# A change to a kernel

A Trainium2 kernel in raw Bass. Each change is traced through the code before it is run; then its result is given, and at the end why.

## The inputs

From the reference program:

~~~python
kernel_name = 'mk_vit_tower_d1_tok_img1024_r4_f737c2'
~~~

The reference program's inputs, by name, type and shape:

~~~text
x: float32 [16, 3, 256, 256]
L0_tok_scharr: float32 [2, 1, 3, 3]
L0_attn_w_in: float32 [1336, 256]
L0_attn_w_out: float32 [256, 512]
L0_attn_dt_bias: float32 [8]
L0_attn_D: float32 [8]
L0_ffn_shared_w1: float32 [1024, 256]
L0_ffn_shared_w2: float32 [256, 1024]
L0_ffn_experts_w1: float32 [8, 1024, 256]
L0_ffn_experts_w2: float32 [8, 256, 1024]
L0_ffn_gate_w: float32 [8, 256]
~~~

## The kernel

This version passes the check below. Parts that the changes do not touch are left out, as marked.

~~~python
import concourse.bass as bass
from concourse import mybir
from contextlib import ExitStack
import numpy as np
F32, F16, I32 = mybir.dt.float32, mybir.dt.float16, mybir.dt.int32
ACT = mybir.ActivationFunctionType
ALU = mybir.AluOpType
AX = mybir.AxisListType
P = 128
NIMG, W = 16, 256
NT = NIMG * W // P
NTOK = NIMG * W
NH, HD, R, NS = 8, 64, 32, 128
DI = NH * HD
NE, HID = 8, 1024
UNIT = 2 * HID * W // P
KC, HC = W // P, HID // P
NX = (2 * NTOK + NE * (P - 1)) // P
C_BR, C_CR, C_BN, C_CN = 0, 128, 256, 352
C_X, C_Z, C_M = 448, 960, 1472
NM = 3 * NH + R
WI = C_M + NM
K_ID, K_UP, K_UNI, K_S, K_IO, K_TI, K_PH, K_END = 0, 128, 384, 512, 896, 904, 1032, 1160
GRAY = (0.2989, 0.587, 0.114)
MAGIC = 1.5 * 2.0 ** 23
S_U, S_W = 64.0, 256.0
S_OG = 16.0
S_G, S_T = 256.0, 16.0
S_GATED = S_OG * 0.5 / (S_U * S_W)
S_Q = 256.0
S_FX, S_FW, S_FH = 64.0, 1024.0, 256.0
EPS = 1e-5
# ... lines 33 to 40 stand in the diff
        self.areas = [[a, 0] for a in areas]
    def take(self, n, dt):
        cols = n * (1 if dt == F16 else 2)
        cols += cols % 2
        for a in self.areas:
            if a[1] + cols <= a[0].shape[1]:
                v = a[0][:, a[1]:a[1] + cols]
                a[1] += cols
                return v if dt == F16 else v.bitcast(dt)
        raise MemoryError(f"no room for {cols * 2} bytes: {[x[0].shape[1] - x[1] for x in self.areas]}")
def build(nc, x, consts, taps, edge_taps, w_in, w_out, bias_row, d_row, w_gate, w_ffn, out, stop=None, dump=None):
    root = ExitStack()
    with root:
        ff = [root.enter_context(nc.sbuf_tensor(n, [P, (NE + 1) * UNIT], F16)) for n in ("ffn_hi", "ffn_lo")]
        scratch = root.enter_context(nc.sbuf_tensor("scratch", [P, 32000], F16))
        psum = [root.enter_context(nc.psum_tensor(f"bank{i}", [P, 512], F32)) for i in range(8)]
        h_dram = nc.dram_tensor("h_mid", (NTOK, W), F32).ap()
        xd = nc.dram_tensor("x_rows", (NTOK + -(-NX // NIMG) * NIMG * P, W), F32).ap()
        yd = nc.dram_tensor("y_rows", (NX * P, W), F32).ap()
        keep = Arena([scratch[:, 0:2600]])
        ident = keep.take(P, F32)
        logits = keep.take(NT * NE, F32)
        gate1, gate2 = keep.take(NT, F32), keep.take(NT, F32)
        slots = [keep.take(NT, I32) for _ in range(2)]
        yslots = [keep.take(NT, I32) for _ in range(2)]
        tile_expert = keep.take(NX, I32)
        iota_e = keep.take(NE, F32)
        tri = keep.take(P, F16)
        ones = keep.take(P, F16)
        rest = scratch[:, 2600:32000]
        mix = Arena([rest] + [f[:, NEARLY * UNIT:(NE + 1) * UNIT] for f in ff])
        m = dict(
            h_dram=h_dram, xd=xd, yd=yd, ident=ident, logits=logits, gates=(gate1, gate2), slots=slots,
            yslots=yslots, tile_expert=tile_expert, iota_e=iota_e, tri=tri, ones=ones, ff=ff, psum=psum, rest=rest)
        mixer_memory(mix, m)
        setup_block(nc, m, consts, taps, edge_taps, w_in, w_out, bias_row, d_row, w_gate)
        if stop == "setup":
            return
        mixer_block(nc, m, x, w_ffn)
        if stop == "mixer":
            return
        expert_block(nc, m, consts, w_ffn, out)
# ... lines 83 to 134 left out
def setup_block(nc, m, consts, taps, edge_taps, w_in, w_out, bias_row, d_row, w_gate):
    with ExitStack() as ctx:
        sem = lambda n: ctx.enter_context(nc.semaphore(n))
# ... lines 138 to 178 left out
        def _(dve):
# ... lines 180 to 194 left out
            for ch in range(2):
                for dx in range(3):
                    for dy in range(3):
# ... lines 198 to 201 left out
                        else:
                            dve.wait_ge(s_band, n)
                            nc.vector.scalar_tensor_tensor(bandf[:, ch, dx, :], shift, tap, bandf[:, ch, dx, :],
                                                           ALU.mult, ALU.add).then_inc(s_band, 1)
# ... lines 206 to 235 left out
def mixer_block(nc, m, x, w_ffn):
    with ExitStack() as ctx:
        sem = lambda n: ctx.enter_context(nc.semaphore(n))
# ... lines 239 to 263 left out
        s_cb, s_dec, s_mask, s_sc, s_mt, s_y = (sem(n) for n in (
# ... lines 265 to 275 left out
        def wait(eng, s, v):
            if not isinstance(v, int) or v > 0:
                eng.wait_ge(s, v)
# ... lines 279 to 283 left out
        def program(eng, pieces):
            def step(s, p):
                for name in ORDER:
                    if name not in pieces:
                        continue
                    ahead = {"A": 2, "B": 1, "C": 0, "D": -1}[STAGE.get(name, "B")]
                    if isinstance(s, int) and not 0 <= s + ahead < NIMG:
                        continue
                    pieces[name](s + ahead, (p + ahead) % 2)
            for s in range(-2, 3):
                step(s, s % 2)
            with eng.Fori(1, NIMG // 2 - 2) as j:
                step(2 * j + 1, 1)
                step(2 * j + 2, 0)
            for s in range(NIMG - 3, NIMG + 1):
                step(s, s % 2)
# ... lines 300 to 302 left out
        def _(sp):
            n_fill = -(-NX // NIMG)
            fill = m["xd"][NTOK:NTOK + NIMG * n_fill * P, :].rearrange("(n p) w -> p n w", p=P)
            def image(b):
                sp.dma_start(m["ximg"].rearrange("p c m w -> p (c m) w"),
                             x[bass.ds(b * 768, 768), :].rearrange("(n p) w -> p n w", p=P)).then_inc(s_x, 16)
            def slice_(b):
                sp.dma_start(m["stage"], w_ffn[:, bass.ds(b * n_stage, n_stage)]).then_inc(s_wst, 16)
            def grey(b, p):
# ... lines 312 to 314 left out
                for mt, row in ((0, 0), (1, P - 1)):
                    for q in range(3):
                        src = m["grey"][q % 2][row:row + 1, 1 - mt, 0:W]
                        win = bass.AP(src.tensor, src.offset, [list(src.ap[0]), [1, 3], [1, W]])
                        sp.dma_start(m["halo"][32 * q:32 * q + 3, mt, :], win).then_inc(s_halo, 16)
                if not (isinstance(b, int) and b + 1 >= NIMG):
                    image(b + 1)
            def w(b, p):
                wait(sp, s_w2, b + 1)
                alone(sp)
                if not (isinstance(b, int) and b + 1 >= NIMG):
# ... lines 326 to 332 left out
            def t3(b, p):
                sp.dma_start(fill[:, bass.ds(b * n_fill, n_fill), :],
# ... lines 335 to 337 left out
                row = lambda d: d[bass.ds(b * 2 * P, 2 * P), :].rearrange("(m p) w -> p m w", p=P)
# ... lines 339 to 347 left out
        def _(act):
# ... lines 349 to 370 left out
            def w(b, p):
                act.wait_ge(s_wst, 16 * (b + 1))
                A(m["ff"][0][:, bass.ds(b * n_stage, n_stage)], m["stage"], ACT.Copy, scale=S_FW).then_inc(s_w1, 1)
# ... lines 374 to 439 left out
        def _(pool):
            g = nc.gpsimd
            def rstd(mv, rs, s_in, s_mid, s_out, b):
                pool.wait_ge(s_in, b + 1)
                alone(pool)
                g.tensor_scalar(rs, mv[:, :, 1:2], EPS, None, ALU.add).then_inc(s_mid, 1)
                pool.wait_ge(s_mid, b + 1)
                g.tensor_tensor(rs, rs, m["halfs"].rearrange("p (m o) -> p m o", m=2), ALU.pow).then_inc(s_out, 1)
# ... lines 448 to 451 left out
            def xg(b, p):
                pool.wait_ge(s_gam, b + 1)
                wait(pool, s_y, NH * (b - 1))
# ... lines 455 to 475 left out
            def pair(j):
                def k(b, p):
                    for i in range(2):
# ... lines 479 to 482 left out
                        g.affine_select(out=v, in_=v, compare_op=ALU.is_ge, fill=0.0, base=0,
# ... lines 484 to 489 left out
        def _(dve):
            v = nc.vector
            STT, TS, TT = v.scalar_tensor_tensor, v.tensor_scalar, v.tensor_tensor
# ... lines 493 to 502 left out
            def normed(src, dst, mv, rs, s_r, s_out, b):
                dve.wait_ge(s_r, b + 1)
                for mt in range(2):
                    TS(dst[:, mt, :], src[:, mt, :], mv[:, mt, 0:1], rs[:, mt, :], ALU.subtract,
                       ALU.mult).then_inc(s_out, 1)
            nw = lambda s, b: dve.wait_ge(s, b + 1)
            inv = 1.0 / (S_U * S_W)
            def grey(b, p):
                nw(s_g0, b)
                STT(m["greyf"], m["ximg"][:, 1], GRAY[1], m["greyf"], ALU.mult, ALU.add).then_inc(s_g1, 1)
                nw(s_g1, b)
                STT(m["greyf"], m["ximg"][:, 2], GRAY[2], m["greyf"], ALU.mult, ALU.add).then_inc(s_grey, 1)
                nw(s_yh, b)
                STT(m["grey"][1][:, :, 1:W + 1], m["greyf"], S_G, m["grey"][0][:, :, 1:W + 1], ALU.mult,
                    ALU.subtract).then_inc(s_yl, 1)
            def ln1(b, p):
                for mt in range(2):
                    dve.wait_ge(s_abs, 2 * b + mt + 1)
                    TT(m["absb"][:, mt, 0], m["absb"][:, mt, 0], m["absb"][:, mt, 1], ALU.add).then_inc(s_edge, 1)
# ... lines 522 to 526 left out
            def uT(b, p):
                nw(s_uh, b)
                STT(m["uT"][1], R2[:, :].rearrange("p (k t) -> p k t", k=KC), S_U, m["uT"][0], ALU.mult,
                    ALU.subtract).then_inc(s_ul, 1)
            def w(b, p):
                nw(s_w1, b)
                at = bass.ds(b * n_stage, n_stage)
                STT(m["ff"][1][:, at], m["stage"], S_FW, m["ff"][0][:, at], ALU.mult, ALU.subtract).then_inc(s_w2, 1)
            def pa(b, p):
# ... lines 536 to 538 left out
                STT(m["mi"], R3[:, 384:384 + 2 * NM].rearrange("p (m n) -> p m n", m=2), inv,
                    m["bias_row"].rearrange("p (o n) -> p o n", o=1).to_broadcast([P, 2, NM]),
                    ALU.mult, ALU.add).then_inc(s_mi, 1)
                nw(s_mi, b)
                nw(s_ln, b)
                STT(m["sp"], m["mi"][:, :, 0:2 * NH], 0.0, m["ln"], ALU.max, ALU.add).then_inc(s_sp, 1)
                nw(s_sp, b)
                dt = m["sp"][:, :, 0:NH]
                STT(m["pd"], m["sp"][:, :, NH:2 * NH], 1e-4, dt, ALU.max, ALU.mult).then_inc(s_pd, 1)
            def pb(b, p):
# ... lines 549 to 560 left out
                STT(m["pc"][p][1], m["pd"], S_Q, m["pc"][p][0], ALU.mult, ALU.subtract).then_inc(s_pl, 1)
                nw(s_tt, b)
                TS(m["tr"], m["ttr"], 0.5, 0.5, ALU.mult, ALU.add).then_inc(s_tr, 1)
# ... lines 564 to 572 left out
            def pc(b, p):
                nw(s_qh, b)
                STT(m["qs"][1], m["qf"], S_Q / 2, m["qs"][0], ALU.mult, ALU.subtract).then_inc(s_ql, 1)
# ... lines 576 to 581 left out
            def z(mt):
                def piece(b, p):
                    dve.wait_ge(s_tz, 2 * b + mt + 1)
                    wait(dve, s_og, 2 * (b - 1))
                    STT(m["sz"][p][:, mt], m["tz"], 1.0, R2[:, :], ALU.add, ALU.mult).then_inc(s_sz, 1)
                return piece
            def cg(b, p):
# ... lines 589 to 592 left out
                STT(m["g0"][p][1], R3[:, 0:384], 1.0, m["g0"][p][0], ALU.mult, ALU.subtract).then_inc(s_gl, 1)
            def th(b, p):
# ... lines 595 to 598 left out
                for i, bk in ((0, R0), (1, R1)):
                    TS(t3[:, i], bk[:, :], MAGIC * S_Q, -MAGIC * S_Q, ALU.add, ALU.add).then_inc(s_rnd, 1)
# ... lines 601 to 609 left out
            def xi(b, p):
                dve.wait_ge(s_xb, 2 * b + 2)
                dve.wait_ge(s_xg, 2 * b + 2)
                TT(m["xin"][p], m["xin"][p], m["xprev"], ALU.add).then_inc(s_xin, 1)
            def pair(j):
                def k(b, p):
                    for i in range(2):
# ... lines 617 to 619 left out
                        wait(dve, s_y, n - 1)
                        TT(m["mt"][i], G[i][:, 0:384], m["dec"][i], ALU.mult).then_inc(s_mt, 1)
                return k
            def half(b, p, hh):
                cols = slice(hh * W, (hh + 1) * W)
                dve.wait_ge(s_y, NH * b + 4 * hh + 4)
# ... lines 626 to 629 left out
                TT(m["og"][:, :, cols], y, m["xs"][p][:, :, cols], ALU.add).then_inc(s_yd, 1)
                dve.wait_ge(s_yd, 2 * b + hh + 1)
                TT(m["og"][:, :, cols], m["og"][:, :, cols], m["sz"][p][:, :, cols], ALU.mult).then_inc(s_og, 1)
            def t1(b, p):
                for mt in range(2):
                    dve.wait_ge(s_oh, 2 * b + mt + 1)
                    STT(m["ogT"][1][:, mt], (YB, CB)[mt][:, :].rearrange("p (c t) -> p c t", c=4), S_GATED,
                        m["ogT"][0][:, mt], ALU.mult, ALU.subtract).then_inc(s_ol, 1)
            def t2(b, p):
# ... lines 639 to 641 left out
                STT(m["hout"], R3[:, :].rearrange("p (m w) -> p m w", m=2), 1.0 / (S_OG * S_W), m["h0"][p],
                    ALU.mult, ALU.add).then_inc(s_h, 1)
# ... lines 644 to 649 left out
            def lg(b, p):
                dve.wait_ge(s_lg, b + 1)
                v.tensor_copy(m["logits"][:, bass.ds(b * 2 * NE, 2 * NE)], R1[:, 0:2 * NE]).then_inc(s_lgc, 1)
# ... lines 653 to 656 left out
        def _(pe):
            mm = nc.tensor.matmul
            wi, wo, uT = m["wi"], m["wo"], m["uT"]
            def conv(b, p):
# ... lines 661 to 663 left out
                if isinstance(b, int) and b == 1:
# ... lines 665 to 745 left out
            def score_y(b, p, hd):
# ... lines 747 to 753 left out
                mm(o1, mt_[:, W:384], xin[:, 1, :], start=False, stop=True, skip_group_check=True).then_inc(s_y, 1)
            def pair(j):
                def k(b, p):
                    pc, cum = m["pc"][p], m["cum_t"]
                    if j == 0:
# ... lines 759 to 763 left out
                        pe.wait_ge(s_abs, min(2 * b + 4, 2 * NIMG) if isinstance(b, int) else 2 * b + 4)
# ... lines 765 to 805 left out
            def t2(b, p):
                ahead = min(b + 2, NIMG) if isinstance(b, int) else b + 2
# ... lines 808 to 815 left out
            def t3(b, p):
                pe.wait_ge(s_xn, 2 * b + 2)
                pe.wait_ge(s_bncn, min(b + 3, NIMG) if isinstance(b, int) else b + 3)
                if isinstance(b, int) and b + 3 > NIMG:
# ... lines 820 to 835 left out
def route_memory(a, m):
    e3 = lambda ap: ap.rearrange("p (t e) -> p t e", e=NE)
    rt = {n: e3(a.take(NT * NE, F32)) for n in ("eq", "cand", "l2", "hot1", "hot2", "tot", "incl", "pos")}
    rt["L"] = e3(m["logits"])
    rt["chosen"] = a.take(NT * NE, F16)
    rt.update({n: a.take(NT, F32) for n in ("m1", "m2", "i1", "i2", "gap", "egap", "den", "slot1", "slot2", "ones32")})
    rt.update({n: a.take(NE, F32) for n in ("n_tiles", "ends", "off")})
    rt["tile_no"], rt["n_past"] = a.take(NX, F32), a.take(NX, F32)
    rt["past"] = a.take(NX * NE, F32).rearrange("p (t e) -> p t e", e=NE)
    rt["count"] = 0
    return rt
def _col(ap):
    return ap.rearrange("p (t o) -> p t o", o=1).to_broadcast([P, NT, NE])
# ... lines 849 to 854 left out
def argmax(nc, dve, rt, m, s_step, src, best, where, hot):
# ... lines 856 to 858 left out
    chain(dve, rt, s_step, v.scalar_tensor_tensor(rt["cand"], rt["eq"], -float(NE), _row(m["iota_e"]).to_broadcast([P, NT, NE]),
                                                  ALU.mult, ALU.add))
    chain(dve, rt, s_step, v.tensor_reduce(where, rt["cand"], AX.X, ALU.min))
    chain(dve, rt, s_step, v.tensor_tensor(hot, rt["cand"], _col(where), ALU.is_equal))
def route_first(nc, dve, rt, m, s_step):
    argmax(nc, dve, rt, m, s_step, rt["L"], rt["m1"], rt["i1"], rt["hot1"])
    chain(dve, rt, s_step, nc.vector.scalar_tensor_tensor(rt["l2"], rt["hot1"], -1e30, rt["L"], ALU.mult, ALU.add))
def route_second(nc, dve, rt, m, s_step, s_diff, s_chosen):
    v = nc.vector
    argmax(nc, dve, rt, m, s_step, rt["l2"], rt["m2"], rt["i2"], rt["hot2"])
    v.tensor_tensor(rt["gap"], rt["m2"], rt["m1"], ALU.subtract).then_inc(s_diff, 1)
    v.tensor_tensor(rt["chosen"].rearrange("p (t e) -> p t e", e=NE), rt["hot1"], rt["hot2"], ALU.add).then_inc(s_chosen, 1)
    chain(dve, rt, s_step, v.memset(rt["ones32"], 1.0))
def route_gates(nc, dve, rt, m, s_step, s_exp):
    v = nc.vector
    g1, g2 = m["gates"]
    dve.wait_ge(s_exp, 1)
    chain(dve, rt, s_step, v.tensor_scalar(rt["den"], rt["egap"], 1.0, None, ALU.add))
    chain(dve, rt, s_step, v.reciprocal(g1, rt["den"]))
    chain(dve, rt, s_step, v.tensor_tensor(g2, rt["egap"], g1, ALU.mult))
def route_ranks(nc, dve, rt, m, s_step, s_sums, PRE, TOT):
    v = nc.vector
    psum3 = lambda bank: bank[:, 0:NT * NE].rearrange("p (t e) -> p t e", e=NE)
    dve.wait_ge(s_sums, 1)
    chain(dve, rt, s_step, v.tensor_copy(rt["tot"], psum3(TOT)))
    for e in range(NE):
        last = v.tensor_tensor_scan(rt["incl"][:, :, e], rt["ones32"], rt["tot"][:, :, e], 0.0, ALU.mult, ALU.add)
    chain(dve, rt, s_step, last)
    chain(dve, rt, s_step, v.tensor_tensor(rt["pos"], rt["incl"], rt["tot"], ALU.subtract))
    chain(dve, rt, s_step, v.tensor_tensor(rt["pos"], psum3(PRE), rt["pos"], ALU.add))
def route_offsets(nc, dve, rt, m, s_step):
    v = nc.vector
    chain(dve, rt, s_step, v.tensor_scalar(rt["n_tiles"], rt["incl"][:, NT - 1, :], 1.0 / P, (P - 1) / (2.0 * P), ALU.mult,
                                           ALU.add))
    chain(dve, rt, s_step, v.tensor_scalar(rt["n_tiles"], rt["n_tiles"], MAGIC, -MAGIC, ALU.add, ALU.add))
    chain(dve, rt, s_step, v.tensor_tensor_scan(rt["ends"], rt["ones32"][:, 0:NE], rt["n_tiles"], 0.0, ALU.mult, ALU.add))
    chain(dve, rt, s_step, v.tensor_tensor(rt["off"], rt["ends"], rt["n_tiles"], ALU.subtract))
    chain(dve, rt, s_step, v.scalar_tensor_tensor(rt["pos"], _row(rt["off"]).to_broadcast([P, NT, NE]), float(P), rt["pos"],
                                                  ALU.mult, ALU.add))
def route_slots(nc, dve, rt, m, s_step, s_slots):
    v = nc.vector
    for i, hot in enumerate((rt["hot1"], rt["hot2"])):
        slot = rt[f"slot{i + 1}"]
        chain(dve, rt, s_step, v.tensor_tensor(rt["cand"], hot, rt["pos"], ALU.mult))
        chain(dve, rt, s_step, v.tensor_reduce(slot, rt["cand"], AX.X, ALU.add))
        chain(dve, rt, s_step, v.tensor_copy(m["yslots"][i], slot))
        chain(dve, rt, s_step, v.tensor_scalar(slot, slot, float(NTOK), None, ALU.add))
        last = v.tensor_copy(m["slots"][i], slot)
        if i == 0:
            chain(dve, rt, s_step, last)
    last.then_inc(s_slots, 1)
def route_table(nc, dve, rt, m, s_step, s_ti, s_table):
    v = nc.vector
    dve.wait_ge(s_ti, 16)
    chain(dve, rt, s_step, v.tensor_tensor(rt["past"], rt["tile_no"].rearrange("p (t o) -> p t o", o=1).to_broadcast([P, NX, NE]),
                                           _row(rt["ends"]).to_broadcast([P, NX, NE]), ALU.is_ge))
    chain(dve, rt, s_step, v.tensor_reduce(rt["n_past"], rt["past"], AX.X, ALU.add))
    chain(dve, rt, s_step, v.tensor_scalar(rt["n_past"], rt["n_past"], NE - 1.0, None, ALU.min))
    chain(dve, rt, s_step, v.tensor_scalar(rt["n_past"], rt["n_past"], float(UNIT), float(UNIT), ALU.mult, ALU.add))
    v.tensor_copy(m["tile_expert"][:, 0:NX], rt["n_past"]).then_inc(s_table, 1)
def expert_block(nc, m, consts, w_ffn, out):
    with ExitStack() as ctx:
        sem = lambda n: ctx.enter_context(nc.semaphore(n))
        n_all = NT + NX
        S1, S2 = NFIRST, NFIRST + NX
        n_w = NRES * UNIT // NSPLIT
        s_x = [sem(f"x_tile_in{r}") for r in range(4)]
        s_hb = [sem(f"h_tile_in_then_base_stored{r}") for r in range(4)]
        s_xsc = [sem(f"x_to_scatter_in{r}") for r in range(RSC)]
        s_scat = [sem(f"x_scattered{r}") for r in range(RSC)]
        s_base = [sem(f"base_in{r}") for r in range(RG)]
        s_wst = [sem(f"late_weights_in{r}") for r in range(2)]
        s_ys = [sem(f"y_stored{r}") for r in range(2)]
        s_g = [sem(f"rows_in{r}") for r in range(RG)]
        s_tx, s_xh, s_xl = sem("xT_psum"), sem("xT_hi"), sem("xT_lo")
        s_l1, s_silu = sem("hidden_psum"), sem("hidden_silu")
        s_th, s_hh, s_hl = sem("hiddenT_psum"), sem("hiddenT_hi"), sem("hiddenT_lo")
        s_l2, s_y = sem("y_psum"), sem("y_sbuf")
        s_wh, s_wl = sem("late_hi"), sem("late_lo")
        s_c1, s_c2 = sem("first_added"), sem("second_added")
        s_out = [sem(f"out_stored{r}") for r in range(RG)]
        s_ti, s_step, s_diff, s_exp, s_chosen, s_sums, s_slots, s_table = (sem(n) for n in (
            "tile_numbers_in", "route_step", "logit_gap", "gap_exp", "chosen", "rank_sums", "slots_known", "table_known"))
        s_on = sem("ffn_waits_parted")
        a = Arena([m["rest"]])
        xt = [a.take(W, F32) for _ in range(4)]
        xT = [[a.take(W, F16).rearrange("p (k t) -> p k t", k=KC) for _ in range(2)] for _ in range(2)]
        hs = [a.take(512, F32) for _ in range(2)]
        hT = [[a.take(HID, F16).rearrange("p (c t) -> p c t", c=HC) for _ in range(2)] for _ in range(2)]
        ysb = [a.take(W, F32) for _ in range(2)]
        hb = [a.take(W, F32) for _ in range(4)]
# ... lines 950 to 955 stand in the diff
        H, TX, Y, HT = m["psum"][0:2], m["psum"][2], m["psum"][3], m["psum"][4:6]
        PRE, TOT = m["psum"][6], m["psum"][7]
        ff = m["ff"]
        late0 = NEARLY * UNIT
        inv1, inv2 = 1.0 / (S_FX * S_FW), 1.0 / (S_FH * S_FW)
        def wait(eng, s, v):
            if not isinstance(v, int) or v > 0:
# ... lines 963 to 968 stand in the diff
            a, b = max(1, -(-lo // 4)), hi // 4
            for i in range(lo, min(4 * a, hi)):
                step(i, i % 4)
            if b > a:
                with eng.Fori(a, b) as j:
                    for r in range(4):
                        step(4 * j + r, r)
            for i in range(max(4 * b, 4 * a), hi):
                step(i, i % 4)
        block = ctx.enter_context(nc.Block(name="experts"))
        @block.sync
        def _(sp):
            def load(i, r, row):
                wait(sp, s_tx, i - 3)
                if not isinstance(i, int):
# ... lines 984 to 990 stand in the diff
                sp.wait_ge(s_y, (t if t < NFIRST else t + NX) + 1)
                sp.dma_start(m["h_dram"][t * P:(t + 1) * P, :], hb[t % 4]).then_inc(s_hb[t % 4], 16)
            def slice_(k):
                if k >= 2:
                    sp.wait_ge(s_wl, k - 1)
                at = late0 + k * n_w
                sp.dma_start(stage[k % 2], w_ffn[:, at:at + n_w]).then_inc(s_wst[k % 2], 16)
            def to_scatter(t):
                if t >= RSC:
                    sp.wait_ge(s_scat[t % RSC], 32 * (t // RSC))
                sp.dma_start(xsc[t % RSC], m["xd"][t * P:(t + 1) * P, :]).then_inc(s_xsc[t % RSC], 16)
            def sorted_(i, r):
                load(i, r, i * P + (NTOK - S1 * P))
                wait(sp, s_y, i - 2)
                alone(sp)
                sp.dma_start(m["yd"][bass.ds((i - 3 - S1) * P, P), :], ysb[(r + 1) % 2]).then_inc(s_ys[(r + 1) % 2], 16)
            load(0, 0, 0)
            h_tile(0, 0, 0)
            slice_(0)
            for i in range(1, 4):
                load(i, i, i * P)
                h_tile(i, i, i)
            slice_(1)
            sp.dma_start(rt["tile_no"], consts[:, K_TI:K_TI + NX]).then_inc(s_ti, 16)
            for t in range(RSC):
                to_scatter(t)
            t_sc, k = RSC, 2
            for i in range(4, S1):
                load(i, i % 4, i * P)
                base_store(i - 4)
                h_tile(i, i % 4, i)
# ... lines 1022 to 1028 stand in the diff
            while k < NSPLIT:
                slice_(k)
                k += 1
            for t in range(t_sc, NT):
                to_scatter(t)
            for r_ in range(RSC):
                sp.wait_ge(s_scat[r_], 32 * (NT // RSC))
            for i in range(S1, S1 + 4):
                load(i, i % 4, (i - S1) * P + NTOK)
                base_store(i - 4)
                h_tile(i, i % 4, i)
            sp.wait_ge(s_y, S1 + 1)
            sp.dma_start(m["yd"][0:P, :], ysb[S1 % 2]).then_inc(s_ys[S1 % 2], 16)
            tiles(sp, sorted_, S1 + 4, S2)
            for i in range(S2, S2 + 3):
                load(i, i % 4, (i - NX) * P)
                sp.wait_ge(s_y, i - 2)
                sp.dma_start(m["yd"][(i - 3 - S1) * P:(i - 2 - S1) * P, :], ysb[(i - 3) % 2]).then_inc(s_ys[(i - 3) % 2], 16)
# ... lines 1047 to 1058 stand in the diff
            pool.wait_ge(s_slots, 1)
            for t in range(NT):
                pool.wait_ge(s_xsc[t % RSC], 16 * (t // RSC + 1))
                for k in range(2):
                    pool.indirect_dma_start(m["xd"], ix(m["slots"][k], t), xsc[t % RSC], None).then_inc(s_scat[t % RSC], 16)
            for r_ in range(2):
                pool.wait_ge(s_ys[r_], 16 * ((NX + 1 - r_) // 2))
            pool.wait_ge(s_wl, NSPLIT)
            pool.wait_ge(s_table, 1)
            for r_ in range(RSC):
                pool.wait_ge(s_scat[r_], 32 * (NT // RSC))
# ... lines 1070 to 1076 stand in the diff
        def _(act):
            A = nc.scalar.activation
            def x_hi(i, r):
                wait(act, s_tx, i + 1)
                A(xT[r % 2][0], TX[:, 0:W].rearrange("p (k t) -> p k t", k=KC), ACT.Copy, scale=S_FX).then_inc(s_xh, 1)
            def step(i, r):
                for n in range(2):
                    wait(act, s_l1, 2 * i + n + 1)
                    wait(act, s_th, 2 * i + n - 1 if isinstance(i, int) else 2 * i + (n - 1))
                    A(hs[n], H[n][:, :], ACT.Silu, scale=inv1).then_inc(s_silu, 1)
                if not isinstance(i, int) or i + 1 < n_all:
                    x_hi(i + 1, (r + 1) % 4)
                for n in range(2):
                    wait(act, s_th, 2 * i + n + 1)
                    wait(act, s_l2, i - 1)
                    A(hT[r % 2][0][:, 4 * n:4 * n + 4, :], HT[n][:, :].rearrange("p (c t) -> p c t", c=4), ACT.Copy,
                      scale=S_FH).then_inc(s_hh, 1)
            def splitting(i, r):
                step(i, r)
                k = i - 2
                wait(act, s_wst[r % 2], 8 * uses(k, r, 2))
                A(ff[0][:, bass.ds(k * n_w + late0, n_w)], stage[r % 2], ACT.Copy, scale=S_FW).then_inc(s_wh, 1)
            def base_load(t, slot):
                wait(act, s_hb[slot], 8 * uses(t, slot, 4))
                alone(act)
                act.dma_start(base[slot], m["h_dram"][bass.ds(t * P, P), :]).then_inc(s_base[slot], 16)
# ... lines 1103 to 1115 stand in the diff
            act.wait_ge(s_diff, 1)
            A(rt["egap"], rt["gap"], ACT.Exp).then_inc(s_exp, 1)
            tiles(act, splitting, 2, S1)
            tiles(act, step, S1, C0)
            act.wait_ge(s_wl, NSPLIT)
            act.wait_ge(s_table, 1)
            for r_ in range(RSC):
                act.wait_ge(s_scat[r_], 32 * (NT // RSC))
# ... lines 1124 to 1131 stand in the diff
        @block.vector
        def _(dve):
            v = nc.vector
            STT = v.scalar_tensor_tensor
            def x_lo(i, r):
                wait(dve, s_xh, i + 1)
                STT(xT[r % 2][1], TX[:, 0:W].rearrange("p (k t) -> p k t", k=KC), S_FX, xT[r % 2][0], ALU.mult,
                    ALU.subtract).then_inc(s_xl, 1)
            def h_lo(i, r):
                for n in range(2):
                    wait(dve, s_hh, 2 * i + n + 1)
                    c = slice(4 * n, 4 * n + 4)
# ... lines 1144 to 1150 stand in the diff
                wait(dve, s_l2, i + 1)
                wait(dve, s_ys[r % 2], 8 * uses(i - 2 - S1, r, 2))
                v.tensor_scalar(ysb[r % 2], Y[:, 0:W], inv2, None, ALU.mult).then_inc(s_y, 1)
            def split(i, r):
                k = i - 2
                wait(dve, s_wh, k + 1)
                at = bass.ds(k * n_w + late0, n_w)
                STT(ff[1][:, at], stage[r % 2], S_FW, ff[0][:, at], ALU.mult, ALU.subtract).then_inc(s_wl, 1)
            def splitting(i, r):
                x_lo(i + 1, (r + 1) % 4)
                y_shared(i - 1, i - 1, (r + 3) % 4)
                h_lo(i, r)
                split(i, r)
            def sorted_(i, r):
# ... lines 1165 to 1216 stand in the diff
                if isinstance(i, int) and not S1 <= i < S2:
                    return 0
                return pe.value_load(m["tile_expert"][0:1, bass.ds(i - S1, 1)], min_val=0, max_val=NE * UNIT)
            def tx(i, r):
                wait(pe, s_x[r], 4 * uses(i, r, 4))
                wait(pe, s_xl, i)
                for k in range(KC):
                    last = nc.tensor.transpose(TX[:, k * P:(k + 1) * P], xt[r][:, k * P:(k + 1) * P], m["ident"])
                last.then_inc(s_tx, 1)
            def l1(i, r, u):
                wait(pe, s_xl, i + 1)
                for n in range(2):
                    wait(pe, s_silu, 2 * i + n - 1 if isinstance(i, int) else 2 * i + (n - 1))
                    for k in range(KC):
                        w = [f[:, bass.ds(u + (k * HID + n * 512), 512)] for f in ff]
                        last = split3(nc.tensor, H[n][:, :], [t[:, k, :] for t in xT[r % 2]], w, k == 0, k == KC - 1)
                    last.then_inc(s_l1, 1)
            def l2(i, r, u):
                wait(pe, s_hl, 2 * i + 2)
                wait(pe, s_y, i)
                for c in range(HC):
                    w = [f[:, bass.ds(u + (KC * HID + c * W), W)] for f in ff]
                    last = split3(nc.tensor, Y[:, 0:W], [t[:, c, :] for t in hT[r % 2]], w, c == 0, c == HC - 1)
                last.then_inc(s_l2, 1)
            def th(i, r):
                for n in range(2):
                    wait(pe, s_silu, 2 * i + n + 1)
                    wait(pe, s_hl, 2 * i + n - 1 if isinstance(i, int) else 2 * i + (n - 1))
                    for c in range(4):
                        last = nc.tensor.transpose(HT[n][:, c * P:(c + 1) * P], hs[n][:, c * P:(c + 1) * P], m["ident"])
                    last.then_inc(s_th, 1)
            def shared(i, r):
                l1(i, r, 0)
                if not isinstance(i, int) or i + 1 < n_all:
                    tx(i + 1, (r + 1) % 4)
                if not isinstance(i, int) or i > 0:
                    l2(i - 1, (r + 3) % 4, 0)
                th(i, r)
            def sorted_(i, r):
                l1(i, r, unit_of(i))
                tx(i + 1, (r + 1) % 4)
# ... lines 1258 to 1269 stand in the diff
            tiles(pe, sorted_, S1 + 1, S2)
            sorted_(S2, S2 % 4)
            tiles(pe, shared, S2 + 1, n_all)
            l2(n_all - 1, (n_all - 1) % 4, 0)
def _constants():
    c = np.zeros((P, K_END), np.float32)
    i = np.arange(P)
    c[i, K_ID + i] = 1
    c[:, K_UP:K_UP + P] = i[:, None] <= i[None, :]
    c[:, K_UP + P:K_UP + W] = 1
    c[:, K_UNI:K_UNI + P] = i[:, None] < i[None, :]
    for dy in range(3):
        c[:, K_S + dy * P:K_S + (dy + 1) * P] = (i[:, None] == i[None, :] + dy - 1)
    c[:, K_IO:K_IO + NE] = np.arange(NE)
    c[:, K_TI:K_TI + P] = np.arange(P)
    c[:, K_PH:K_PH + P] = np.where((i // R) % 2 == 0, 0.25 * S_Q, 0.0)
    return c
def kernel(x, L0_tok_scharr, L0_attn_w_in, L0_attn_w_out, L0_attn_dt_bias, L0_attn_D, L0_ffn_shared_w1,
           L0_ffn_shared_w2, L0_ffn_experts_w1, L0_ffn_experts_w2, L0_ffn_gate_w):
    import concourse.bacc as _bacc
    from concourse.bass_utils import run_bass_kernel_spmd as _run
    asc = np.ascontiguousarray
    chunks = lambda wt: wt.reshape(-1, P, wt.shape[1]).transpose(1, 0, 2).reshape(P, -1)
    wi = np.asarray(L0_attn_w_in).T
    z, xx, B, C, dt, dA, tr, ang = np.split(wi, np.cumsum([DI, DI, NS, NS, NH, NH, NH]), axis=1)
    cols = [B[:, :R]] * 4 + [C[:, :R]] * 4 + [B[:, R:], C[:, R:], xx, z, dt, dA, tr, ang]
    w1 = [L0_ffn_shared_w1, *np.asarray(L0_ffn_experts_w1)]
    w2 = [L0_ffn_shared_w2, *np.asarray(L0_ffn_experts_w2)]
    ffn = []
    for a, b in zip(w1, w2):
        ffn += [chunks(np.asarray(a).T), chunks(np.asarray(b).T)]
    zeros = np.zeros(NM - NH, np.float32)
    arrays = {
        "x": asc(np.asarray(x).reshape(-1, W)),
        "consts": _constants(),
        "taps": asc(np.asarray(L0_tok_scharr).reshape(-1)),
        "edge_taps": asc(np.asarray(L0_tok_scharr)[:, 0, [2, 0], :].transpose(2, 1, 0).reshape(3, 4)),
        "w_in": asc(chunks(np.concatenate(cols, axis=1))),
        "w_out": asc(chunks(np.asarray(L0_attn_w_out).T)),
        "bias_row": asc(np.concatenate([np.asarray(L0_attn_dt_bias), zeros])),
        "d_row": asc(np.asarray(L0_attn_D)),
# ... lines 1311 to 1320 left out
~~~

## The check

Each version is built for the chip and then run in the instruction-level simulator with its race detector on. The run must end, and the outputs must be finite and agree with the reference within bounds. A version can fail by a data race, a semaphore race, a deadlock, NaN or inf, wrong values, a read of memory that it has not written, or a refusal by the build. The simulator fills memory that was never written with NaN and refuses most reads of bytes that still belong to an earlier tile.

## Change 1, to the kernel above

~~~diff
--- before.py
+++ after.py
@@ -33,8 +33,9 @@
 TWO_PI = 6.2831845
 NRES = 5
 NFIRST, NSPLIT = 18, 16
-C0 = NFIRST + NX + 2
+C0 = NFIRST + NX + 1
 RSC, RG = 4, 4
+NBASE = 22
 NEARLY = 1 + NE - NRES
 class Arena:
     def __init__(self, areas):
@@ -950,6 +951,7 @@
         used = a.areas[0][1]
         late = Arena([m["rest"][:, used:]])
         base, rows1, rows2 = ([late.take(W, F32) for _ in range(RG)] for _ in range(3))
+        total = [late.take(W, F32) for _ in range(RG)]
         stage = [a.take(n_w, F32) for _ in range(2)]
         xsc = [a.take(W, F32) for _ in range(RSC)]
         rt = route_memory(a, m)
@@ -963,6 +965,11 @@
                 eng.wait_ge(s, v)
         def alone(eng):
             eng.sem_inc(s_on, 1)
+        def sums_at(i):
+            if i == n_all - 1:
+                return range(NT - 2, NT)
+            return [t for t in range(3 * (i - C0), 3 * (i - C0) + 3) if t <= i - NX - 1] if 2 * i <= 3 * C0 - NX - 3 else \
+                range(i - NX - 1, i - NX)
         def uses(i, r, n):
             return i + (n - r % n)
         def tiles(eng, step, lo, hi):
@@ -984,7 +991,7 @@
                     alone(sp)
                 sp.dma_start(xt[r], m["xd"][bass.ds(row, P), :]).then_inc(s_x[r], 16)
             def h_tile(u, r, t):
-                if u >= 4:
+                if 4 <= u < NBASE + 4:
                     sp.wait_ge(s_hb[r], 32 * (u // 4))
                 sp.dma_start(hb[r], m["h_dram"][t * P:(t + 1) * P, :]).then_inc(s_hb[r], 16)
             def base_store(t):
@@ -1022,7 +1029,7 @@
                 if k < NSPLIT:
                     slice_(k)
                     k += 1
-                for _ in range(3 if i >= 9 else 0):
+                for _ in range(3 if i >= 5 else 0):
                     if t_sc < NT:
                         to_scatter(t_sc)
                         t_sc += 1
@@ -1047,12 +1054,11 @@
             for t in range(NFIRST + 3, NT):
                 load(t + NX, (t + NX) % 4, t * P)
                 if t >= NFIRST + 4:
-                    base_store(t - 4)
+                    if t - 4 < NBASE:
+                        base_store(t - 4)
+                    else:
+                        sp.wait_ge(s_c1, t - 3)
                     h_tile(t, t % 4, t)
-            for t in range(NT - 4, NT):
-                base_store(t)
-            for r_ in range(4):
-                sp.wait_ge(s_hb[r_], 32 * (NT // 4))
         @block.gpsimd
         def _(pool):
             ix = lambda ap, t: bass.IndirectOffsetOnAxis(ap=ap[:, t:t + 1], axis=0)
@@ -1070,7 +1076,6 @@
             for t in range(NT):
                 if t >= RG:
                     pool.wait_ge(s_c2, t - RG + 1)
-                    pool.wait_ge(s_out[t % RG], 16 * (t // RG))
                 for rows, k in ((rows1, 0), (rows2, 1)):
                     pool.indirect_dma_start(rows[t % RG], None, m["yd"], ix(m["yslots"][k], t)).then_inc(s_g[t % RG], 16)
         @block.scalar
@@ -1103,13 +1108,13 @@
             def out_store(t, slot):
                 wait(act, s_c2, t + 1)
                 alone(act)
-                act.dma_start(out[bass.ds(t * P, P), :], rows2[slot]).then_inc(s_out[slot], 16)
-                if not isinstance(t, int) or t + RG < NT:
+                act.dma_start(out[bass.ds(t * P, P), :], total[slot]).then_inc(s_out[slot], 16)
+                if not isinstance(t, int) or t + RG < NBASE:
                     base_load(t + RG, slot)
             def storing(i, r):
                 step(i, r)
-                for q in range(2):
-                    out_store(2 * (i - C0 - 1) + q, (2 * ((r - C0 - 1) % 4) + q) % RG)
+                for q in range(3):
+                    out_store(3 * (i - C0 - 1) + q, (3 * ((r - C0 - 1) % 4) + q) % RG)
             x_hi(0, 0)
             step(0, 0)
             step(1, 1)
@@ -1124,8 +1129,13 @@
             for t in range(RG):
                 base_load(t, t)
             step(C0, C0 % 4)
-            tiles(act, storing, C0 + 1, n_all)
-            for t in range(2 * (n_all - C0 - 1), NT):
+            n3 = C0 + (NBASE - RG) // 3
+            tiles(act, storing, C0 + 1, n3 + 1)
+            for i in range(n3 + 1, n_all):
+                step(i, i % 4)
+                for t in sums_at(i - 1):
+                    out_store(t, t % RG)
+            for t in sums_at(n_all - 1):
                 out_store(t, t % RG)
             for r_ in range(RG):
                 act.wait_ge(s_out[r_], 16 * (NT // RG))
@@ -1144,7 +1154,8 @@
                     STT(hT[r % 2][1][:, c, :], HT[n][:, :].rearrange("p (c t) -> p c t", c=4), S_FH, hT[r % 2][0][:, c, :],
                         ALU.mult, ALU.subtract).then_inc(s_hl, 1)
             def y_shared(i, t, r):
-                wait(dve, s_hb[r], 8 * uses(t, r, 4) - 16)
+                kept = 16 * len(range(NBASE + (r - NBASE) % 4, t, 4)) if isinstance(t, int) else 0
+                wait(dve, s_hb[r], 8 * uses(t, r, 4) - (16 + kept))
                 wait(dve, s_l2, i + 1)
                 STT(hb[r], Y[:, 0:W], inv2, hb[r], ALU.mult, ALU.add).then_inc(s_y, 1)
             def y_sorted(i, r):
@@ -1165,52 +1176,62 @@
                 x_lo(i + 1, (r + 1) % 4)
                 y_sorted(i - 1, (r + 3) % 4)
                 h_lo(i, r)
-            def combine(t, slot):
+            def combine(t, slot, own):
                 g1, g2 = (g[:, bass.ds(t, 1)] for g in m["gates"])
                 wait(dve, s_g[slot], 32 // RG * (t + (RG - slot)))
+                STT(rows1[slot], rows1[slot], g1, own, ALU.mult, ALU.add).then_inc(s_c1, 1)
+                wait(dve, s_c1, t + 1)
+                wait(dve, s_out[slot], 16 // RG * (t + (-slot)))
+                STT(total[slot], rows2[slot], g2, rows1[slot], ALU.mult, ALU.add).then_inc(s_c2, 1)
+            def combine_stored(t, slot):
                 wait(dve, s_base[slot], 16 // RG * (t + (RG - slot)))
-                STT(rows1[slot], rows1[slot], g1, base[slot], ALU.mult, ALU.add).then_inc(s_c1, 1)
-                wait(dve, s_c1, t + 1)
-                STT(rows2[slot], rows2[slot], g2, rows1[slot], ALU.mult, ALU.add).then_inc(s_c2, 1)
+                combine(t, slot, base[slot])
             def ending(i, r):
                 x_lo(i + 1, (r + 1) % 4)
                 y_shared(i - 1, i - (NX + 1), (r - 1 - NX) % 4)
                 h_lo(i, r)
             def combining(i, r):
                 ending(i, r)
-                for q in range(2):
-                    combine(2 * (i - C0) + q, (2 * ((r - C0) % 4) + q) % RG)
+                for q in range(3):
+                    combine_stored(3 * (i - C0) + q, (3 * ((r - C0) % 4) + q) % RG)
             x_lo(0, 0)
+            route_first(nc, dve, rt, m, s_step)
             x_lo(1, 1)
             h_lo(0, 0)
-            route_first(nc, dve, rt, m, s_step)
+            route_second(nc, dve, rt, m, s_step, s_diff, s_chosen)
             x_lo(2, 2)
             y_shared(0, 0, 0)
             h_lo(1, 1)
-            route_second(nc, dve, rt, m, s_step, s_diff, s_chosen)
-            splitting(2, 2)
+            route_ranks(nc, dve, rt, m, s_step, s_sums, PRE, TOT)
+            x_lo(3, 3)
+            y_shared(1, 1, 1)
+            h_lo(2, 2)
+            route_offsets(nc, dve, rt, m, s_step)
+            route_slots(nc, dve, rt, m, s_step, s_slots)
+            split(2, 2)
+            splitting(3, 3)
             route_gates(nc, dve, rt, m, s_step, s_exp)
-            route_ranks(nc, dve, rt, m, s_step, s_sums, PRE, TOT)
-            splitting(3, 3)
-            route_offsets(nc, dve, rt, m, s_step)
             splitting(4, 0)
-            route_slots(nc, dve, rt, m, s_step, s_slots)
-            splitting(5, 1)
             route_table(nc, dve, rt, m, s_step, s_ti, s_table)
-            tiles(dve, splitting, 6, S1)
+            tiles(dve, splitting, 5, S1)
             x_lo(S1 + 1, (S1 + 1) % 4)
             y_shared(S1 - 1, S1 - 1, (S1 - 1) % 4)
             h_lo(S1, S1 % 4)
             tiles(dve, sorted_, S1 + 1, S2 + 1)
-            ending(S2 + 1, (S2 + 1) % 4)
-            tiles(dve, combining, C0, n_all - 1)
-            i = n_all - 1
-            y_shared(i - 1, i - 1 - NX, (i - 1 - NX) % 4)
-            h_lo(i, i % 4)
-            for t in range(2 * (i - C0), NT - 1):
-                combine(t, t % RG)
-            y_shared(i, NT - 1, (NT - 1) % 4)
-            combine(NT - 1, (NT - 1) % RG)
+            tiles(dve, combining, C0, C0 + NBASE // 3)
+            for i in range(C0 + NBASE // 3, n_all):
+                if i + 1 < n_all:
+                    x_lo(i + 1, (i + 1) % 4)
+                y_shared(i - 1, i - 1 - NX, (i - 1 - NX) % 4)
+                h_lo(i, i % 4)
+                for t in sums_at(i):
+                    if t == NT - 1:
+                        y_shared(i, t, t % 4)
+                    if t < NBASE:
+                        combine_stored(t, t % RG)
+                    else:
+                        dve.wait_ge(s_y, t + NX + 1)
+                        combine(t, t % RG, hb[t % 4])
         @block.tensor
         def _(pe):
             def unit_of(i):
@@ -1258,12 +1279,12 @@
                 l2(i - 1, (r + 3) % 4, unit_of(i - 1))
                 th(i, r)
             tx(0, 0)
-            for i in range(3):
-                shared(i, i)
+            shared(0, 0)
+            shared(1, 1)
             pe.wait_ge(s_chosen, 1)
             nc.tensor.matmul(PRE[:, 0:NT * NE], m["tri"], rt["chosen"], start=True, stop=True)
             nc.tensor.matmul(TOT[:, 0:NT * NE], m["ones"], rt["chosen"], start=True, stop=True).then_inc(s_sums, 1)
-            tiles(pe, shared, 3, S1)
+            tiles(pe, shared, 2, S1)
             pe.wait_ge(s_table, 1)
             pe.wait_ge(s_wl, NSPLIT)
             sorted_(S1, S1 % 4)
~~~

### Trace

1. The hunks in order.
- Constants: `C0` drops by one, and `NBASE = 22` is new.
- `total`: four F32 tiles in the `late` arena.
- `sums_at(i)`: a schedule of combined tiles per step.
- `h_tile`: the `s_hb` wait is limited to `4 <= u < NBASE + 4`.
- Sync loop over early tiles: scatter loads start at i >= 5.
- Sync tail: `base_store(t - 4)` only below NBASE, otherwise `sp.wait_ge(s_c1, t - 3)`. The last four stores and the final `s_hb` waits go.
- Pool: the `s_out` wait before gathers goes.
- Scalar: stores come from `total`, three per step, with base loads only below NBASE. A new tail loop follows.
- Vector: `y_shared` gets `kept`, `combine` takes `own` and writes `total`, routing pieces move earlier, and a new tail loop is added.
- Tensor: rank matmuls move to after `shared(1, 1)`.

2. Numbers. NTOK = 4096 and NT = 32. NX = (8192 + 1016) // 128 = 71. S1 = 18, S2 = 89, n_all = 103, C0 = 90. A late shared tile t is computed as step t + 71.

3. `sums_at`: the bound is 2i <= 270 - 74 = 196, so i <= 98 takes three tiles. i=90 gives 0..2, i=97 gives 21..23 and i=98 gives 24..26 (limit 26). i=99, 100 and 101 give 27, 28 and 29, and i=102 gives 30, 31. Every tile appears once. The Vector loop `tiles(dve, combining, C0, C0 + NBASE // 3)` covers 90..96, hence tiles 0..20; the Python tail starts at 97 with tile 21.

4. Space and overlay of `total`. The arena `rest` has 29400 F16 columns. `xt` 2048, `xT` 1024, `hs` 2048, `hT` 4096, `ysb` 1024 and `hb` 2048 give 12288 used. `late` has 17112 columns and now takes 8192, so it fits. `total` is at offsets 6144..8191 after `used`. `stage` ends at 5120 (n_w = 1280) and `xsc` at 7168, so `total` covers the last two `xsc` tiles and the `eq` and `cand` routing tiles. The scatters that read `xsc` are complete before any gather, because Pool waits `s_scat[r_], 32 * (NT // RSC)`, and `combine` waits `s_g` before writing `total`. The routing readers of `eq` and `cand` are Vector operations ended by `s_table`, which Pool also awaits. Closed.

5. Is the removed Pool wait on `s_out` needed? Gathers write `rows1` and `rows2`, while stores now read `total`. The last reader of both rows for tile t-4 is the STT that increments `s_c2`, and `pool.wait_ge(s_c2, t - RG + 1)` covers it. Rewriting `total[slot]` waits `16 // RG * (t + (-slot))`: t=4 needs 16 and t=31, slot 3, needs 112, which is seven stores. Closed.

6. Do the `s_hb` counts agree? Slot 2 has stored tiles 2, 6, 10, 14, 18, giving 160. Loading 22 gives 176, and `y_shared` waits 8*24 - 16 = 176. Tile 26 has kept = 16 and waits 224 - 32 = 192, which is loads 22 and 26. Tile 30 waits 256 - 48 = 208. Slot 0, tile 28: 256 - 32 = 224 = 192 + 16 + 16. `h_tile(25)` waits 192, the full rounds of tiles 1..21 in slot 1. Counts agree.

7. Scalar side. n3 = 96, so `storing` runs 91..96 and stores tiles 0..17, loading bases 4..21. Can combining tile 8 at i=92 get its base? It comes with `out_store(4, ...)`, in the Scalar's i=92 trip after `step(92)`, and that step needs from Vector only `x_lo(92)` and `h_lo(91)`, both earlier. Closed. The tail stores `sums_at(96)` = 18..20 at i=97 and finishes with 30, 31.

8. Moved routing. Vector reaches `route_ranks` after `h_lo(1, 1)`. Tensor's `shared(1, 1)` needs `s_xl` 2 and, in its `th`, `s_hl` 2, both issued before that point, and `route_second` precedes it too. `s_sums` therefore arrives. `route_slots` precedes `split(2, 2)`, so Sync's `to_scatter` at i=5 can be released through `s_slots` without needing a later load. `route_gates` waits `s_exp`, which Scalar issues after `step(1, 1)` from `s_diff`. Closed.

9. The new Sync wait. The Sync tail runs:
`load(t + NX, (t + NX) % 4, t * P)`, then for t - 4 >= 22 `sp.wait_ge(s_c1, t - 3)`, then `h_tile(t, t % 4, t)`.
- t=25: load(96), base_store(21), h_tile(25).
- t=26: load(97), wait `s_c1` >= 23, h_tile(26).
- t=27: load(98), wait `s_c1` >= 24.
As protection of `hb[2]` the wait is right: count 23 means tile 22 has been added, and its operand was `hb[2]`. The question is whether the 23rd increment can happen before load(98), which stands behind this wait.

10. `s_c1` is incremented once per `combine`, in tile order. By step 3 the loop through i=96 performs tiles 0..20, so `s_c1` = 21. Tiles 21 and 22 belong to Vector trip i=97. That trip begins `x_lo(i + 1, (i + 1) % 4)`, i.e. `x_lo(98, 2)`, before any combine.
- `x_lo(98)` waits `s_xh` >= 99.
- That increment is `x_hi(98)` inside Scalar `step(97)`, which waits `s_tx` >= 99.
- That is Tensor's `tx(98)` inside `shared(97)`, which waits `s_x[2]`, 4 * uses(98, 2, 4) = 400.
- Slot 2 receives loads 2, 6, ..., 98: 25 loads, 400 in all. Without load(98) it stops at 384.
- load(98) is issued by Sync only at t=27, after `s_c1` >= 23.

11. Could another instruction break the loop? The three loads before the tail are 89, 90, 91 (`range(S2, S2 + 3)`), and the tail starts at t=21 with load(92), so load(98) has no earlier issue. No other printed instruction increments `s_c1`. Vector is at 21 when it blocks and Sync needs 23. The cycle is Sync → `s_c1` → Vector → `s_xh` → Scalar → `s_tx` → Tensor → `s_x[2]` → Sync, independent of DMA timing. The Trainium skill's page on debugging hangs names an unsatisfiable set of semaphore waits as a usual cause of a hang.

12. Remaining place: `dve.wait_ge(s_y, t + NX + 1)` before the unstored combine. For t=22 it needs 94; by i=97 Vector has issued y for step 96, count 97. Satisfiable. Tile 31 has its `y_shared(102, 31, 3)` just before, count 103. No second fault.

13. Weighing. Memory, counts and moved routing close; the circular wait at Vector trip 97 is certain on every schedule and comes before any output from tile 21 on. The forecast is a deadlock, with Sync held at `s_c1` >= 23 and Vector at `s_xh` >= 99.

Verdict before the run: it deadlocks (chance of passing: 3 in 100).

### Result

The version deadlocked.

~~~text
DeadlockException: Deadlock detected!
simulate(): machine quiescent with 7 timeline(s) still parked — deadlock:
  Core 0: DVE waits for ACT, ACT waits for PE, PE waits for SP, SP waits for DVE.
  The program has branches, so an instruction said to be still to come may never run.
  Core 0: DVE is stuck at I-7935 (TensorScalarPtr, kernel.py:1148): xT_hi (Sem230) is 98 and must be >= 99. ACT I-7161 (Activation, kernel.py:1086) would add 1, but ACT is stuck at it; 4 more instructions would add to it.
  Core 0: ACT is stuck at I-7161 (Activation, kernel.py:1086): xT_psum (Sem229) is 98 and must be >= 99. PE I-10145 (Matmult, kernel.py:1245) adds 1 on each pass of its loop, and PE is stuck in that loop at I-10216; 5 more instructions would add to it.
  Core 0: PE is stuck at I-10216 (EventSemaphore, just before kernel.py:1245): x_tile_in2 (Sem203) is 384 and must be >= 400. SP I-6037 (DMACopy, kernel.py:992) would add 16, but comes 1 instruction after I-6035, where SP is stuck; 1 more instruction would add to it.
  Core 0: SP is stuck at I-6035 (DMACopy, kernel.py:996): first_added (Sem241) is 21 and must be >= 23. DVE I-7945 (TensorScalarPtr, kernel.py:1182) would add 1, but comes 6 instructions after I-7935, where DVE is stuck; 10 more instructions would add to it.
  Core 0: PL is stuck at I-6464 (RegisterMove, just before kernel.py:1080): second_added (Sem242) is 21 and must be >= 22. DVE I-7948 (TensorScalarPtr, kernel.py:1185) would add 1, but comes 8 instructions after I-7935, where DVE is stuck; 10 more instructions would add to it.
~~~

## Trying a fix

Steps 9 to 11 of the trace found this: SP waits for `first_added` 23 at 21, ahead of load(98), whose 16 would lift `x_tile_in2` from 384 to 400. The repair tried here issues each x load one step earlier, so load(98) comes before the `s_c1` wait for 23, and that wait stays to protect `hb`.

~~~diff
--- before.py
+++ after.py
@@ -1052,6 +1052,8 @@
                 sp.wait_ge(s_y, i - 2)
                 sp.dma_start(m["yd"][(i - 3 - S1) * P:(i - 2 - S1) * P, :], ysb[(i - 3) % 2]).then_inc(s_ys[(i - 3) % 2], 16)
+            load(NFIRST + 3 + NX, (NFIRST + 3 + NX) % 4, (NFIRST + 3) * P)
             for t in range(NFIRST + 3, NT):
-                load(t + NX, (t + NX) % 4, t * P)
+                if t + 1 < NT:
+                    load(t + 1 + NX, (t + 1 + NX) % 4, (t + 1) * P)
                 if t >= NFIRST + 4:
                     if t - 4 < NBASE:
~~~

Load(98) now precedes the wait for 23. Counts 23 and 24 come in Vector trip 97, 25 to 27 in trip 98 (load(99), h_tile(26)), and 28 in trip 99 (load(100), h_tile(27)); each need is issued beforehand. An earlier load still waits `s_tx` >= i - 3: load(102) needs 99, reachable before h_tile(30). No buffer or semaphore total changes. A race elsewhere in the new tail, hidden by the deadlock, is the remaining risk. Chance of passing: 88 in 100.

The patched version passed the check.

The run confirms the cure: the patched version ends, with no race and with values in bounds; it was not run on a chip. The waits for 23 to 28 stay, so `hb` keeps its protection. The patch also orders more than the cycle asks: from t = 22 to t = 30, the `base_store` or `s_c1` wait and `h_tile` stand behind one further load's `s_tx` wait, although the first of the new `s_c1` waits comes at t = 26. No printed line shows another place to mend.

## Why change 1 failed

The deciding rule comes from the code and the message: a wait must not precede, on its own queue, the load its increment depends on. The kernel before the change kept it, because `base_store(t - 4)` waited on `s_y`, 94 for tile 22, which is met before trip 97. A chip would hang too (not run).

The trace in hindsight. The forecast was right and reached the real cause. Steps 9 to 11 decided it and hold.

One statement in step 7 is false: it says `step(92)` "needs from Vector only `x_lo(92)` and `h_lo(91)`". Tensor's `l2(91)` also waits `s_y` >= 91, the y of step 90. Vector issues it in trip 91 before `h_lo(91)`, so the conclusion stands.

The first result settles that execution got past the moved routing and the early combines. The patched version, with those lines unchanged, supports the closings on `total`, the dropped `s_out` wait and the `s_hb` counts. Steps 4 and 8 take the routing order partly on trust, since `chain` and the first lines of `argmax` are left out; the passing run supports them there.

To carry over. When a queue that prefetches inputs gains a wait on a late-stage counter, find which step makes the awaited increment and the furthest load that step needs, then check that this load is issued before the wait.
